# A change to a kernel

A Trainium2 kernel in raw Bass. Each change is traced through the code before it is run; then its result is given, and at the end why.

## The inputs

The reference program's inputs, by name, type and shape:

~~~text
L0_attn_x: float32 [2, 1024, 256]
L0_attn_Wq: float32 [256, 256]
L0_attn_bq: float32 [256]
L0_attn_Wk: float32 [256, 64]
L0_attn_bk: float32 [64]
L0_attn_Wv: float32 [256, 64]
L0_attn_bv: float32 [64]
L0_attn_Wo: float32 [256, 256]
L0_attn_bo: float32 [256]
L0_ffn_w_gate: int8 [256, 1024]
L0_ffn_w_up: int8 [256, 1024]
L0_ffn_w_down: int8 [1024, 256]
L0_ffn_s_gate: float32 [1024]
L0_ffn_s_up: float32 [1024]
L0_ffn_s_down: float32 [256]
L1_attn_Wq: float32 [256, 2048]
L1_attn_Wk: float32 [256, 2048]
L1_attn_Wv: float32 [256, 2048]
L1_attn_Wa: float32 [256, 16]
L1_attn_ba: float32 [16]
L1_attn_Wb: float32 [256, 16]
L1_attn_bb: float32 [16]
L1_attn_Wg: float32 [256, 2048]
L1_attn_Wo: float32 [2048, 256]
L1_attn_conv_q_w: float32 [2048, 1, 4]
L1_attn_conv_q_b: float32 [2048]
L1_attn_conv_k_w: float32 [2048, 1, 4]
L1_attn_conv_k_b: float32 [2048]
L1_attn_conv_v_w: float32 [2048, 1, 4]
L1_attn_conv_v_b: float32 [2048]
L1_attn_ln_w: float32 [128]
L1_attn_ln_b: float32 [128]
L1_ffn_up_weight: float32 [1024, 256]
L1_ffn_down_weight: float32 [256, 1024]
L1_ffn_up_scale: float32 [1024]
L1_ffn_down_scale: float32 [256]
L1_ffn_output_scale: float32 [1]
~~~

## The kernel

This version passes the check below. Parts that the changes do not touch are left out, as marked.

~~~python
from contextlib import ExitStack, contextmanager
import numpy as np
import concourse.bass as bass
from concourse import mybir
F32 = mybir.dt.float32
BF16 = mybir.dt.bfloat16
ALU = mybir.AluOpType
ACT = mybir.ActivationFunctionType
AX = mybir.AxisListType
B, T, E = 2, 1024, 256
P = 128
NT = B * T // P
TB = T // P
KE = E // P
TOK = B * T
HQ, HKV, D = 32, 8, 8
G = HQ // HKV
BIG = -1.0e30
HALF = 512
EPS = 1e-5
@contextmanager
def phase(nc):
    before = nc.snapshot_sems()
# ... lines 24 to 27 left out
class Loop:
    def __init__(self):
        self.i = 0
    def at(self, n, per):
        return n + self.i * per
def load_and_project(nc, ps, x_tok, cst, dram, w, later):
    with phase(nc) as ctx:
        sb = lambda n, s, d=F32: ctx.enter_context(nc.sbuf_tensor(n, s, d))
        sem = lambda n: nc.alloc_semaphore(n)
        xT = sb("p_xT", [P, KE, TOK])
# ... lines 38 to 51 left out
        ident, v_aug = cst["ident"], cst["v_aug"]
        x_in, w_in = sem("p_x_in"), sem("p_w_in")
# ... lines 54 to 58 left out
        low, stored = sem("p_low"), [sem("p_stored0"), sem("p_stored1")]
# ... lines 60 to 203 left out
def attention(nc, ps, y_tok, cst, dram):
    with phase(nc) as ctx:
        sb = lambda n, s, d=F32: ctx.enter_context(nc.sbuf_tensor(n, s, d))
        sem = lambda n: nc.alloc_semaphore(n)
        ident, identb, neg_qk, neg_kq, v_aug = (cst[n] for n in ("ident", "identb", "neg_qk", "neg_kq", "v_aug"))
# ... lines 209 to 226 left out
        high, rest, mid, rest2, low = (sem(f"a_{n}") for n in ("high", "rest", "mid", "rest2", "low"))
# ... lines 228 to 289 left out
        def _(sp):
            lp = Loop()
            def load(dst_q, dst_k, u, arrived):
                b, kv = u // HKV, u % HKV
                for j in range(len(Q_PARTS)):
                    sp.dma_start(dst_q[j * D:(j + 1) * D, :, :],
                                 dram["q"][Q_PARTS[j], bass.ds(kv * (G * D), G * D), bass.ds(b * T, T)]
                                 .rearrange("(g d) t -> d g t", d=D)).then_inc(arrived, 16)
                    sp.dma_start(dst_k[j * D:(j + 1) * D, :],
                                 dram["k"][K_PARTS[j], bass.ds(kv * D, D), bass.ds(b * T, T)]).then_inc(arrived, 16)
# ... lines 300 to 358 left out
        def _(pe):
            lp = Loop()
            n_item, n_step, n_pv, n_out = [0], [0], [0], [0]
            def item(it):
                kind, u, g, x = it
                p, bank = u % 2, S1 + n_item[0] % 2
# ... lines 365 to 379 left out
            def scores(u, s):
                j, g = s // G, s % G
                p, bank = u % 2, ST + 2 * (s % 2)
# ... lines 383 to 398 left out
            def products(u, j, half):
                p = u % 2
                first = half == 0 or j * P >= HALF
# ... lines 402 to 437 left out
        def _(act):
# ... lines 439 to 441 left out
            def exponentials(u, s):
# ... lines 443 to 447 left out
                bank = ST + 2 * (s % 2)
# ... lines 449 to 464 left out
        def _(dve):
# ... lines 466 to 469 left out
            def item(it):
                kind, u, g, x = it
                p, bank = u % 2, S1 + n_item[0] % 2
# ... lines 473 to 509 left out
class Norm:
    def __init__(self, nc, ctx, name, x_tok, cst):
        sb = lambda n, s, d=F32: ctx.enter_context(nc.sbuf_tensor(f"{name}_{n}", s, d))
        sem = lambda n: nc.alloc_semaphore(f"{name}_{n}")
        self.nc, self.x, self.pow_half = nc, x_tok, cst["pow_half"]
        self.tmp, self.st = sb("tmp", [P, BT, E]), sb("st", [P, BT, 6])
        self.mv, self.rs = sb("mv", [P, 2, BT, 2]), sb("rs", [P, 2, 2, BT])
        self.chain, self.links = sem("chain"), 0
        self.stats, self.eps_in, self.rstd, self.done = sem("stats"), sem("eps_in"), sem("rstd"), sem("normed")
    def link(self, dve, ins):
        self.links += 1
        ins.then_inc(self.chain, 1)
        dve.wait_ge(self.chain, self.links)
    def residual(self, dve, n, acc, scale, freed):
        nc, xs = self.nc, self.x[:, n * BT:(n + 1) * BT, :]
        if scale is None:
            ins = nc.vector.tensor_tensor(xs, acc, xs, ALU.add)
        else:
            self.link(dve, nc.vector.tensor_tensor(self.tmp[:], acc, scale.unsqueeze(1).to_broadcast([P, BT, E]), ALU.mult))
            ins = nc.vector.tensor_tensor(xs, self.tmp[:], xs, ALU.add)
# ... lines 530 to 559 left out
def output_projection(nc, ps, x_tok, y_tok, cst, w):
    with phase(nc) as ctx:
        sb = lambda n, s, d=F32: ctx.enter_context(nc.sbuf_tensor(n, s, d))
        sem = lambda n: nc.alloc_semaphore(n)
        yT = sb("o_yT", [P, 2, KE, HALF])
        wo, bo = sb("o_wo", [P, KE, E]), sb("o_bo", [P, E])
        w_in, biased = sem("o_w_in"), sem("o_biased")
        turned, evacuated, projected, freed = sem("o_turned"), sem("o_evacuated"), sem("o_projected"), sem("o_freed")
        norm = Norm(nc, ctx, "o", x_tok, cst)
        ident = cst["ident"]
# ... lines 570 to 625 left out
class Weights:
    def __init__(self, nc, ctx, t, w):
        sb = lambda n, s, d=F32: ctx.enter_context(nc.sbuf_tensor(f"{t}_{n}", s, d))
        self.t, self.w, self.n_up = t, w, w["up"].shape[0]
        self.arrived, self.count = ctx.enter_context(nc.semaphore(f"{t}_w_in")), 0
# ... lines 631 to 642 left out
        for dst, src in loads:
            sp.dma_start(dst, src).then_inc(self.arrived, 16)
        self.count = 16 * len(loads)
def feed_forward(nc, ps, x_tok, cst, w, gated, out=None):
    t, NU = w.t, w.n_up
    with phase(nc) as ctx:
        sb = lambda n, s, d=F32: ctx.enter_context(nc.sbuf_tensor(f"{t}_{n}", s, d))
        sem = lambda n: nc.alloc_semaphore(f"{t}_{n}")
        xT, x_rest = sb("xT", [P, KE, HALF]), sb("x_rest", [P, KE, HALF])
# ... lines 652 to 662 left out
        ident = cst["ident"]
# ... lines 664 to 716 left out
        def _(act):
# ... lines 718 to 721 left out
            def high_x(n):
# ... lines 723 to 727 left out
                for k in range(KE):
# ... lines 729 to 731 left out
                    nc.scalar.activation(xp[:, n % 2, 0, k, :], xT[:, k, :], ACT.Copy).then_inc(x_high, 1)
# ... lines 733 to 749 left out
            for n in range(BLK):
                for c in range(NC):
# ... lines 752 to 757 left out
                    if gated:
                        nc.scalar.activation(h1[:, m % 2], ps[:, UP + 2 * (m % 2), :], ACT.Silu, scale=w.up_scale[:, 0, c:c + 1]).then_inc(act_done, 1)
                    else:
                        nc.scalar.activation(h[:, m % DEEP], ps[:, UP + 2 * (m % 2), :], ACT.Relu, scale=w.up_scale[:, 0, c:c + 1]).then_inc(h_ready, 1)
# ... lines 762 to 777 left out
        def _(dve):
            dve.wait_ge(w.arrived, w.count)
            if not gated:
                nc.vector.tensor_scalar(wu[:, 0], w.up[:, 0], 0.0, None, ALU.is_lt).then_inc(neg, 1)
                nc.vector.tensor_scalar(wd[:], w.down, 0.0, None, ALU.is_lt).then_inc(neg, 1)
                nc.vector.tensor_scalar(w.down_scale[:], w.down_scale[:], w.out_scale[:, 0:1], None, ALU.mult).then_inc(folded, 1)
# ... lines 784 to 786 left out
            def rest_x(n):
                for k in range(KE):
# ... lines 789 to 791 left out
                    nc.vector.tensor_tensor(x_rest[:, k, :], xT[:, k, :], xp[:, n % 2, 0, k, :], ALU.subtract).then_inc(x_left, 1)
# ... lines 793 to 805 left out
            def low(m):
# ... lines 807 to 815 left out
            for n in range(BLK):
                for c in range(NC):
                    m = n * NC + c
                    if gated:
# ... lines 820 to 822 left out
                        nc.vector.scalar_tensor_tensor(h[:, m % DEEP], ps[:, UP + 2 * (m % 2) + 1, :], w.up_scale[:, 1, c:c + 1],
                                                       h1[:, m % 2], ALU.mult, ALU.mult).then_inc(h_ready, 1)
# ... lines 825 to 846 left out
            close(BLK - 1)
            norm.statistics(dve, BLK - 1, freed)
            norm.normalise(dve, BLK - 1)
H, DK = 16, 128
# ... lines 851 to 858 stand in the diff
    bias = np.stack([g[f"L1_attn_conv_{n}_b"].reshape(H, DK) for n in "kqv"])
    par = np.concatenate([conv.transpose(1, 2, 0, 3).reshape(H, DK, 12), bias.transpose(1, 2, 0),
                          np.zeros((H, DK, 1), np.float32)], 2)
    rows, cols = np.arange(P)[:, None], np.arange(P)[None, :]
# ... lines 863 to 887 stand in the diff
        logits, zs, mags, exps, lns, las, chain = (sem(n) for n in ("logits", "zs", "mags", "exps", "lns", "las", "chain"))
        sums, decays, ones_made = sem("sums"), sem("decays"), sem("ones_made")
        ident, upto, above, below = cst["ident"], cst["upto"], cst["above"], cst["below"]
        NG = NT // 4 * KE
        block = ctx.enter_context(nc.Block())
        by_unit = lambda t: t.rearrange("p (b c) h -> p b h c", b=B)
        @block.sync
# ... lines 895 to 900 stand in the diff
        @block.tensor
        def _(pe):
            for g in range(NG):
# ... lines 904 to 911 left out
            pe.wait_ge(w_in, 32)
            for n in range(NT):
                for k in range(KE):
# ... lines 915 to 920 stand in the diff
            for n, m in enumerate((above, upto, below, ones)):
                nc.tensor.matmul(ps[:, 4 + n, 0:HUNITS * TB], m[:], flat, start=True, stop=True).then_inc(sums, 1)
        @block.scalar
        def _(act):
            for g in range(0, NG, 2):
                act.wait_ge(turned, g + 1)
# ... lines 927 to 933 stand in the diff
            for n in range(4):
                nc.scalar.activation(gl[:, n, :], ps[:, 4 + n, 0:HUNITS * TB], ACT.Exp).then_inc(decays, 1)
        @block.vector
        def _(dve):
            n = [0]
            def link(ins):
                n[0] += 1
                ins.then_inc(chain, 1)
                dve.wait_ge(chain, n[0])
            for g in range(1, NG, 2):
                dve.wait_ge(turned, g + 1)
                nc.vector.tensor_copy(xT[:, g % KE, g // KE * HALF:(g // KE + 1) * HALF], ps[:, g % 2, :]).then_inc(out_d, 1)
            dve.wait_ge(w_in, 32)
            dve.wait_ge(logits, 1)
            nc.vector.tensor_tensor(z[:], ps[:, 2, :].rearrange("p (n h) -> p n h", h=2 * H),
                                    bab[:].unsqueeze(1).to_broadcast([P, NT, 2 * H]), ALU.add).then_inc(zs, 1)
            dve.wait_ge(zs, 1)
            nc.vector.scalar_tensor_tensor(mag[:], z[:, :, 0:H], -1.0, z[:, :, 0:H], ALU.mult, ALU.max).then_inc(mags, 1)
            dve.wait_ge(exps, 2)
# ... lines 953 to 998 stand in the diff
        tn = sb("tn", [64, TB, 64])
        y2 = sb("y2", [P, TB, 64])
        tt = two("tt", [P, TB, P])
# ... lines 1002 to 1004 left out
        o_g = two("o_g", [P, T])
        st6, mv, ve, rs = sb("st6", [P, 2, TB, 6]), sb("mv", [P, TB, 2]), sb("ve", [P, TB]), sb("rs", [P, TB])
        c_in, c_made = nc.alloc_semaphore("d_c_in"), nc.alloc_semaphore("d_c_made")
# ... lines 1008 to 1024 stand in the diff
        PROJ, RING, INV, KS, QS = 0, 2, 4, 6, 7
        LV = 2 * len(LEVELS)
        LOOPED = (HUNITS - 4) // 2
# ... lines 1028 to 1046 stand in the diff
        late += [(PLACES["turn_v"], ("v_turn", 0)), (PLACES["turn_v"] + 0.01, ("v_turn", 1)), (PLACES["turn_k"], ("k_turn", 0)), (PLACES["turn_k"] + 0.001, ("k_turn", 1))]
        scan = spread([("scan", c, k) for c in range(TB) for k in range(3)], PLACES["scan"], PLACES["scan_end"])
        post = [(PLACES["stats"], ("stats",))] + spread([("norm", 0), ("norm", 1)], PLACES["norm"], PLACES["norm"] + 0.02)
        post += spread([("o_turn", 0), ("o_turn", 1)], PLACES["turn_o"], PLACES["turn_o"] + 0.03)
# ... lines 1051 to 1056 left out
        class Engine:
# ... lines 1058 to 1060 left out
            def wait(self, name, n, k):
                s, count, start = SEM[name]
                self.eng.wait_ge(s, self.lp.at(n * count + k + start, 2 * count))
            def passed(self):
                self.eng.sem_inc(past[self.eng], 1)
            def walk(self, do):
                def steps(lst, base):
                    for n, s in lst:
                        if s[0] in do:
                            do[s[0]](n, n + base, *s[1:])
                steps([(0, s) for _, s in sorted(early)], 0)
                steps(stage((0, late), (1, early)), 0)
                steps(stage((0, scan), (1, late), (2, early)), 0)
                with self.eng.Fori(0, LOOPED) as i:
                    self.lp.i = i
                    steps(stage((0, post), (1, scan), (2, late), (3, early)), i * 2)
                    steps(stage((1, post), (2, scan), (3, late), (4, early)), i * 2)
                self.lp.i = LOOPED - 1
                for parts in (((2, post), (3, scan), (4, late), (5, early)), ((3, post), (4, scan), (5, late)), ((4, post), (5, scan)), ((5, post),)):
                    steps(stage(*parts), 2 * (LOOPED - 1))
        inc = lambda ins, name: ins.then_inc(SEM[name][0], 1)
        @block.sync
        def _(sp):
# ... lines 1084 to 1090 stand in the diff
                             a["dw"][bass.ds(h, 1)].rearrange("o p k i d -> (o p) (k i d)")).then_inc(w_in[p], 16)
                sp.dma_start(par[p][:], a["dpar"][bass.ds(h, 1)].rearrange("o p n -> (o p) n")).then_inc(w_in[p], 16)
            def ahead(n, u):
                E_.wait("silu", n, 3)
                fetch(n % 2, u + 2)
            def fetch_gate(p, u):
                sp.dma_start(wg[p][:].rearrange("p k d -> p (k d)"),
                             a["dwg"][bass.ds(u % H, 1)].rearrange("o p k d -> (o p) (k d)")).then_inc(wg_in[p], 16)
            def ahead_gate(n, u):
                E_.wait("gproj", n, 2)
                fetch_gate(n % 2, u + 2)
            def fetch_wo(p, u):
                sp.dma_start(wo[p][:], a["wo1"].rearrange("(h p) n -> h p n", p=P)[bass.ds(u % H, 1)].rearrange("o p n -> (o p) n")).then_inc(wo_in[p], 16)
# ... lines 1104 to 1122 stand in the diff
            for n in range(2, 4):
                ahead_wo(n, HUNITS - 6 + n)
        @block.gpsimd
# ... lines 1126 to 1173 stand in the diff
            W = E_.wait
            pe.sem_inc(SEM["pw"][0], 2 * TB)
            pe.sem_inc(SEM["o_turned"][0], 4)
            pe.sem_inc(SEM["outp"][0], 8)
            def ring(reader):
                n = len(E_.ring)
                if n >= 2:
                    W(*E_.ring[n - 2])
                E_.ring.append(reader)
                return RING + n % 2
            def proj(n, u, i, h):
                p = n % 2
                if i == 0 and h == 0:
                    pe.wait_ge(w_in[p], E_.lp.at(32 * (n // 2 + 1), 32))
# ... lines 1188 to 1195 left out
            def gate_(n, u, h):
                bank = ring(("graw", n, h + 1))
                if h == 0:
                    pe.wait_ge(wg_in[n % 2], E_.lp.at(16 * (n // 2 + 1), 16))
                for k in range(KE):
# ... lines 1201 to 1215 stand in the diff
                    last = nc.tensor.transpose(ps[:, bank, c * P:(c + 1) * P], kq[n % 2][:, 4 * j + c, 0, :], ident[:])
                inc(last, "k_turned")
            def v_turn(n, u, j):
                bank = ring(("v_tok", n, j + 1))
# ... lines 1220 to 1223 left out
            def packed(h, lhs, rhs):
                for c in range(h * TB // 2, (h + 1) * TB // 2):
                    for q in range(NQ):
                        r = slice(q * QB, (q + 1) * QB)
                        last = nc.tensor.matmul(ps[r, INV + h, c * QB:(c + 1) * QB], lhs(c, r), rhs[r, c, :], start=True, stop=True)
# ... lines 1229 to 1235 stand in the diff
                E_.passed()
                inc(packed(h, lambda c, r: ap[n % 2][r, c, 0, r], tp), "y")
            def z(n, u, l, h):
                W("ym", n, 2 * l + h + 1)
# ... lines 1240 to 1249 left out
            def z64(n, u):
# ... lines 1251 to 1265 left out
            def z128(n, u):
# ... lines 1267 to 1297 left out
                    inc(nc.tensor.matmul(ps[:, QS, 0:P], ap[p][:, c, 1, :], w_sb[:], start=True, stop=True), "pw")
            def o_turn(n, u, j):
                bank = ring(("affine", n, j + 1))
# ... lines 1301 to 1304 left out
            def out(n, u, q):
                bank = ring(("added", n, q + 1))
                if q == 0:
                    pe.wait_ge(wo_in[n % 2], E_.lp.at(16 * (n // 2 + 1), 16))
                W("gated", n, q // 2 + 1)
                for t in range(2):
# ... lines 1311 to 1317 stand in the diff
        def _(act):
            E_ = Engine(act)
            W = E_.wait
            def raw_(n, u, i, h):
# ... lines 1322 to 1325 left out
                inc(nc.scalar.activation(raw[i][:, c], ps[:, PROJ + h, :], ACT.Copy), "raw")
            def gate_(n, u, h):
                bank = RING + len(E_.ring) % 2
                E_.ring.append(0)
# ... lines 1330 to 1343 stand in the diff
            def v_turn(n, u, j):
                bank = RING + len(E_.ring) % 2
                E_.ring.append(0)
                W("v_turned", n, j + 1)
                W("pw", n - 2, TB)
                inc(nc.scalar.activation(vtok[n % 2][:, 4 * j:4 * j + 4, :].rearrange("p c d -> p (c d)"), ps[:, bank, :], ACT.Copy), "v_tok")
            def diag(n, u):
# ... lines 1351 to 1360 left out
            def z64(n, u):
# ... lines 1362 to 1366 left out
            def z128(n, u):
# ... lines 1368 to 1376 left out
            def o_turn(n, u, j):
                bank = RING + len(E_.ring) % 2
                E_.ring.append(0)
                W("o_turned", n, j + 1)
                W("gated", n - 1, j + 1)
                inc(nc.scalar.activation(o_aff[:, j * HALF:(j + 1) * HALF], ps[:, bank, :], ACT.Identity, bias=ln2[:, 1:2],
# ... lines 1383 to 1390 stand in the diff
            E_ = Engine(dve)
            W = E_.wait
            dve.sem_inc(SEM["o"][0], 1)
            dve.sem_inc(SEM["gated"][0], 4)
            dve.sem_inc(SEM["added"][0], 4)
            nc.vector.memset(ps[:, INV, :], 0.0).then_inc(c_made, 1)
            def conv(n, u, i, m):
                d, j = m + 1, 2 - m
                if m == 0:
# ... lines 1400 to 1428 stand in the diff
                W("k_turned", n, j + 1)
                inc(nc.vector.tensor_tensor(ktok[n % 2][:, 4 * j:4 * j + 4, :], ps[:, bank, :].rearrange("p (c d) -> p c d", d=P),
                                            ss[n % 2][:, S_BGC, 4 * j:4 * j + 4].unsqueeze(2).to_broadcast([P, 4, P]), ALU.mult), "k_tok")
            def v_turn(n, u, j):
# ... lines 1433 to 1439 stand in the diff
                    r = slice(q * QB, (q + 1) * QB)
                    inc(nc.vector.tensor_tensor(ttp[r, cs], ap[n % 2][r, cs, 0, r], first[r].unsqueeze(1).to_broadcast([QB, TB // 2, QB]),
                                                ALU.mult), "first")
                W("first", n, (h + 1) * NQ)
                inc(nc.vector.tensor_tensor(ttp[:, cs], ttp[:, cs], eye[:].unsqueeze(1).to_broadcast([P, TB // 2, QB]), ALU.add), "ttp0")
            def first_(n, u):
# ... lines 1446 to 1452 left out
                inc(nc.vector.tensor_tensor(ym[:, cs], half_of(h), low[:, l].unsqueeze(1).to_broadcast([P, TB // 2, QB]), ALU.mult), "ym")
# ... lines 1454 to 1456 left out
                inc(nc.vector.tensor_tensor(tp[:, cs], tp[:, cs], half_of(h), ALU.subtract), "tp")
# ... lines 1458 to 1461 left out
                inc(nc.vector.tensor_copy(ym[:], v), "ym")
# ... lines 1463 to 1465 left out
            def scan_(n, u, c, part):
# ... lines 1467 to 1471 left out
                elif part == 2:
                    if c < TB - 1:
# ... lines 1474 to 1476 left out
                        else:
                            ins = nc.vector.scalar_tensor_tensor(state[:], state[:], ss[p][:, S_GC, c:c + 1], ps[:, KS, 0:P], ALU.mult, ALU.add)
# ... lines 1479 to 1483 left out
                    else:
                        W("qs_out", n, c)
                        ins = nc.vector.tensor_tensor(o_sb[p][:, c, :], ps[:, QS, 0:P], os_[c % 2][:], ALU.add)
# ... lines 1487 to 1489 left out
            def stats(n, u):
# ... lines 1491 to 1506 left out
            def out(n, u, q):
                bank = RING + len(E_.ring) % 2
                E_.ring.append(0)
                xs = x_tok[:, bass.ds((u // H) * TB + 2 * q, 2), :]
# ... lines 1511 to 1519 stand in the diff
        norm = Norm(nc, ctx, "w", x_tok, cst)
        block = ctx.enter_context(nc.Block())
        @block.sync
        def _(sp):
# ... lines 1524 to 1532 left out
                if n >= 1:
                    norm.normalise(dve, n - 1)
            norm.normalise(dve, BLK - 1)
def delta_layer(nc, ps, x_tok, cst, a):
# ... lines 1537 to 1544 stand in the diff
    freqs = (np.float32(10000.0) ** (-(np.float32(2.0) * np.arange(D // 2, dtype=np.float32)) / np.float32(D))).astype(np.float32)
    theta = (pos * freqs[np.arange(P) % (D // 2)][:, None]).astype(np.float32)
    sign = np.where(np.arange(P) % D < D // 2, -1.0, 1.0).astype(np.float32)[:, None]
    return {
# ... lines 1549 to 1554 left out
def build(nc, a, out):
    ctx = ExitStack()
    with ctx:
        sb = lambda n, s, d=F32: ctx.enter_context(nc.sbuf_tensor(n, s, d))
        ps = ctx.enter_context(nc.psum_tensor("ps", [P, 8, HALF], F32))
        x_tok = sb("x_tok", [P, NT, E])
        cst = {"ident": sb("ident", [P, P]), "identb": sb("identb", [P, P], BF16), "neg_qk": sb("neg_qk", [P, P], BF16),
               "neg_kq": sb("neg_kq", [P, P], BF16), "pow_half": sb("pow_half", [P, 8]), "above": sb("above", [P, P]),
               "upto": sb("upto", [P, P]), "below": sb("below", [P, P])}
        scratch = {"x": a["x"].rearrange("(n p) c -> n p c", p=P),
                   "q": nc.dram_tensor("scratch_q", [3, HQ * D, TOK], BF16).ap(),
                   "k": nc.dram_tensor("scratch_k", [3, HKV * D, TOK], BF16).ap()}
        o = out.rearrange("(n p) c -> n p c", p=P)
        cst["in"], cst["in_n"] = ctx.enter_context(nc.semaphore("c_in")), 64
        made = ctx.enter_context(nc.semaphore("c_made"))
        with nc.Block() as block:
# ... lines 1571 to 1578 left out
            def _(dve):
                dve.wait_ge(cst["in"], cst["in_n"])
                nc.vector.tensor_copy(cst["identb"][:], cst["ident"][:]).then_inc(made, 1)
                nc.vector.tensor_scalar(cst["neg_qk"][:], cst["above"][:], BIG, None, ALU.mult).then_inc(made, 1)
                nc.vector.tensor_scalar(cst["neg_kq"][:], cst["upto"][:], -BIG, BIG, ALU.mult, ALU.add).then_inc(made, 1)
        first_ffn = ExitStack()
        w0 = Weights(nc, first_ffn, "g", {"up": a["f0_up"], "down": a["f0_down"], "up_scale": a["f0_us"], "down_scale": a["f0_ds"]})
        with ExitStack() as layer:
            cst["v_aug"] = layer.enter_context(nc.sbuf_tensor("v_aug", [P, NT, HKV, VW], F32))
            for name, shape in (("q1", [P, G, T]), ("k1", [P, T]), ("q2", [P, G, T]), ("k2", [P, T])):
                cst[name] = [layer.enter_context(nc.sbuf_tensor(f"{name}_{p}", shape, BF16)) for p in range(2)]
# ... lines 1590 to 1601 left out
        feed_forward(nc, ps, x_tok, cst, w1, False, out=o)
# ... lines 1603 to 1629 left out
~~~

## The check

Each version is built for the chip and then run in the instruction-level simulator with its race detector on. The run must end, and the outputs must be finite and agree with the reference within bounds. A version can fail by a data race, a semaphore race, a deadlock, NaN or inf, wrong values, a read of memory that it has not written, or a refusal by the build. The simulator fills memory that was never written with NaN and refuses most reads of bytes that still belong to an earlier tile. The race detector takes semaphore waits and drains, with what follows from them, as order. Queue order serves between TensorE's matmuls and transposes, except in the row-tile case below; on another engine it does not order a compute instruction's write after an earlier compute instruction's read, whatever the distance. It also counts as data races, when nothing orders them, two engines on one PSUM bank and 32-partition quadrant, reads included; two matmuls from different row tiles of one tiling mode into one bank and quadrant; and two Pool instructions in which different Q7 cores both read or both write the same 16 partitions, the cores being counted from each operand's start partition. A wait on an engine's compute instruction covers its earlier compute instructions. Most reads of SBUF or PSUM bytes last written under another tensor's name are refused, padding included.

## Change 1, to the kernel above

~~~diff
--- before.py
+++ after.py
@@ -851,8 +851,10 @@
 HUNITS = B * H
 QB = 32
 LEVELS = (2, 4, 8, 16)
-S_LA, S_BETA, S_NGEX, S_G, S_BGC, S_GC = range(6)
-NS = 6
+S_BETA, S_NGEX, S_G, S_BGC, S_GC = range(5)
+NS = 5
+KK = 1.0 / DK
+W1 = P + 1
 def delta_inputs(g):
     w = np.stack([g["L1_attn_" + n].reshape(KE, P, H, DK) for n in ("Wk", "Wq", "Wv", "Wg")])
     conv = np.stack([g[f"L1_attn_conv_{n}_w"].reshape(H, DK, 4) for n in "kqv"])
@@ -863,25 +865,24 @@
     r, c = np.arange(P)[:, None] % QB, np.arange(QB)[None, :]
     low = [((r // n) % 2 == 1) & (c // n == r // n - 1) for n in LEVELS]
     first = (r % 2 == 0) & (c == r + 1)
-    half = 0.5 * np.ones((1, 16), np.float32)
-    half[0, 0:4] = half[0, 12] = 0.5 * DK ** -0.5
     return {
         "dw": w[:3].transpose(3, 2, 1, 0, 4), "dwg": w[3].transpose(2, 1, 0, 3), "dpar": par, "wab": np.concatenate([g["L1_attn_Wa"], g["L1_attn_Wb"]], 1),
         "bab": np.concatenate([g["L1_attn_ba"], g["L1_attn_bb"]]), "ln": np.stack([g["L1_attn_ln_w"], g["L1_attn_ln_b"]], 1),
         "wo1": g["L1_attn_Wo"],
-        "c_half": half.astype(np.float32),
         "c_below": (rows > cols).astype(np.float32),
         "c_low": np.stack(low, 1).astype(np.float32),
         "c_first": -first.astype(np.float32),
         "c_eye": (r == c).astype(np.float32),
     }
-def delta_scalars(nc, ps, x_tok, xT, sc, cst, a):
+def delta_scalars(nc, ps, x_tok, xT, sc, cst, a, alpha_rows):
     with phase(nc) as ctx:
         sb = lambda n, s, d=F32: ctx.enter_context(nc.sbuf_tensor(f"e_{n}", s, d))
         sem = lambda n: nc.alloc_semaphore(f"e_{n}")
         wab, bab, ones = sb("wab", [P, KE, 2 * H]), sb("bab", [P, 2 * H]), sb("ones", [P, P])
         z, mag, em, ln1 = sb("z", [P, NT, 2 * H]), sb("mag", [P, NT, H]), sb("em", [P, NT, H]), sb("ln1", [P, NT, H])
-        eb, eb1 = sb("eb", [P, NT, H]), sb("eb1", [P, NT, H])
+        eb, eb1 = sb("eb", [P, NT, 2 * H]), sb("eb1", [P, NT, 2 * H])
+        al, alT = sb("al", [P, HUNITS * TB]), sb("alT", [P, 2, P])
+        al_made, al_turned, al_out, al_stored = sem("al_made"), sem("al_turned"), sem("al_out"), sem("al_stored")
         gl = sb("gl", [P, 4, HUNITS * TB])
         la = sb("la", [P, HUNITS, TB])
         w_in, turned, out_a, out_d = sem("w_in"), sem("turned"), sem("out_a"), sem("out_d")
@@ -895,6 +896,9 @@
         def _(sp):
             sp.dma_start(wab[:], a["wab"].rearrange("(k p) n -> p k n", p=P)).then_inc(w_in, 16)
             sp.dma_start(bab[:], a["bab"].partition_broadcast(P)).then_inc(w_in, 16)
+            sp.wait_ge(al_out, 2)
+            sp.dma_start(alpha_rows.rearrange("(j p) t -> p j t", p=P), alT[:]).then_inc(al_stored, 16)
+            sp.wait_ge(al_stored, 16)
         @block.gpsimd
         def _(pool):
             nc.gpsimd.memset(ones[:], 1.0).then_inc(ones_made, 1)
@@ -915,6 +919,9 @@
                     last = nc.tensor.matmul(ps[:, 2, n * 2 * H:(n + 1) * 2 * H], xT[:, k, n * P:(n + 1) * P], wab[:, k, :],
                                             start=(k == 0), stop=(k == KE - 1))
             last.then_inc(logits, 1)
+            pe.wait_ge(al_made, B)
+            for j in range(2):
+                nc.tensor.transpose(ps[:, 3, j * P:(j + 1) * P], al[:, j * P:(j + 1) * P], ident[:]).then_inc(al_turned, 1)
             pe.wait_ge(las, B)
             pe.wait_ge(ones_made, 1)
             flat = la[:].rearrange("p u c -> p (u c)")
@@ -927,7 +934,7 @@
                 nc.scalar.activation(xT[:, g % KE, g // KE * HALF:(g // KE + 1) * HALF], ps[:, g % 2, :], ACT.Copy).then_inc(out_a, 1)
             act.wait_ge(mags, 1)
             nc.scalar.activation(em[:], mag[:], ACT.Exp, scale=-1.0).then_inc(exps, 1)
-            nc.scalar.activation(eb[:], z[:, :, H:2 * H], ACT.Exp, scale=-1.0).then_inc(exps, 1)
+            nc.scalar.activation(eb[:], z[:], ACT.Exp, scale=-1.0).then_inc(exps, 1)
             act.wait_ge(exps, 1)
             nc.scalar.activation(ln1[:], em[:], ACT.Ln, bias=1.0).then_inc(lns, 1)
             act.wait_ge(sums, 4)
@@ -953,46 +960,49 @@
             link(nc.vector.tensor_scalar(eb1[:], eb[:], 1.0, None, ALU.add))
             link(nc.vector.reciprocal(eb[:], eb1[:]))
             for b in range(B):
-                link(nc.vector.tensor_copy(sc[:, b * H:(b + 1) * H, S_BETA, :], by_unit(eb[:])[:, b]))
+                nc.vector.tensor_copy(al[:].rearrange("p (u c) -> p u c", c=TB)[:, b * H:(b + 1) * H, :], by_unit(eb[:, :, 0:H])[:, b]).then_inc(al_made, 1)
+            for b in range(B):
+                link(nc.vector.tensor_scalar(sc[:, b * H:(b + 1) * H, S_BETA, :], by_unit(eb[:, :, H:2 * H])[:, b], KK, None, ALU.mult))
             dve.wait_ge(lns, 1)
             for b in range(B):
                 nc.vector.scalar_tensor_tensor(la[:, b * H:(b + 1) * H, :], by_unit(z[:, :, 0:H])[:, b], 0.0, by_unit(ln1[:])[:, b],
                                                ALU.min, ALU.subtract).then_inc(las, 1)
             dve.wait_ge(las, B)
-            link(nc.vector.tensor_copy(sc[:, :, S_LA, :], la[:]))
+            for j in range(2):
+                dve.wait_ge(al_turned, 2)
+                nc.vector.tensor_copy(alT[:, j, :], ps[:, 3, j * P:(j + 1) * P]).then_inc(al_out, 1)
             dve.wait_ge(decays, 4)
             u = lambda t: t.rearrange("p (u c) -> p u c", c=TB)
-            link(nc.vector.tensor_scalar(sc[:, :, S_NGEX, :], u(gl[:, 0]), -1.0, None, ALU.mult))
-            link(nc.vector.tensor_copy(sc[:, :, S_G, :], u(gl[:, 1])))
-            link(nc.vector.tensor_tensor(sc[:, :, S_BGC, :], u(gl[:, 2]), sc[:, :, S_BETA, :], ALU.mult))
+            link(nc.vector.tensor_scalar(sc[:, :, S_NGEX, :], u(gl[:, 0]), -KK, None, ALU.mult))
+            link(nc.vector.tensor_scalar(sc[:, :, S_G, :], u(gl[:, 1]), KK, None, ALU.mult))
+            link(nc.vector.scalar_tensor_tensor(sc[:, :, S_BGC, :], u(gl[:, 2]), 1.0 / KK, sc[:, :, S_BETA, :], ALU.mult, ALU.mult))
             link(nc.vector.tensor_copy(sc[:, :, S_GC, :], u(gl[:, 3])))
 PLACES = {
-    "load": 0.0427, "first_proj": 0.04, "proj_step": 0.25, "second_half": 0.0727, "tap": 0.1516, "conv": 0.1646, "conv_step": 0.04, "tanh": 0.25,
+    "load": 0.0427, "first_proj": 0.04, "proj_step": 0.25, "second_half": 0.0727, "tap": 0.1516, "conv": 0.1646, "conv_step": 0.04,
     "silu_end": 0.0906, "pair_end": 0.2877, "mask_0": 0.26, "mask_1": 0.4215, "inverse": 0.44, "join": 0.75, "join_end": 0.9848,
     "gate": 0.5, "gate_end": 0.8, "turn_v": 0.7624, "turn_k": 0.99,
     "scan": 0.0, "scan_end": 0.988,
     "stats": 0.0013, "norm": 0.0973, "turn_o": 0.1226, "out": 0.2, "out_end": 0.3676,
 }
-def delta_heads(nc, ps, x_tok, xT, sc, cst, a):
+def delta_heads(nc, ps, x_tok, xT, sc, cst, a, alpha_rows):
     with phase(nc) as ctx:
         sb = lambda n, s, d=F32: ctx.enter_context(nc.sbuf_tensor(f"d_{n}", s, d))
         two = lambda n, s: [sb(f"{n}{p}", s) for p in range(2)]
         SEM = {}
         def sem(name, count, start=0):
             SEM[name] = (nc.alloc_semaphore("d_" + name), count, start)
-        ident, identb, neg_kq, upto, below = (cst[n] for n in ("ident", "identb", "neg_kq", "upto", "below"))
-        half, low, first, eye = sb("half", [P, 16]), sb("low", [P, len(LEVELS), QB]), sb("first", [P, QB]), sb("eye", [P, QB])
+        ident = cst["ident"]
+        low, first, eye = sb("low", [P, len(LEVELS), QB]), sb("first", [P, QB]), sb("eye", [P, QB])
         ln, ln2 = sb("ln", [P, 2]), sb("ln2", [P, 2])
         w, wg = two("w", [P, KE, 3, DK]), two("wg", [P, KE, DK])
         wo = two("wo", [P, E])
-        par, par2 = two("par", [P, 16]), two("par2_", [P, 16])
+        par = two("par", [P, 16])
         ss = two("ss", [P, NS, TB])
-        raw, acc, th = ([sb(f"{n}{i}", [P, T]) for i in range(3)] for n in ("raw", "acc", "th"))
+        raw, acc = ([sb(f"{n}{i}", [P, T]) for i in range(3)] for n in ("raw", "acc"))
         kq = two("kq", [P, TB, 2, P])
         vT = sb("vT", [P, T])
         gate = two("gate", [P, T])
-        seg = two("seg", [P, P])
-        dec = two("dec", [P, P + 1])
+        abc, eyeb, dec = two("abc", [P, TB, W1]), sb("eyeb", [P, TB, W1]), sb("dec", [P, TB, W1])
         ap = two("ap", [P, TB, 2, P])
         ktok, vtok = two("ktok", [P, TB, P]), two("vtok", [P, TB, P])
         tp, ttp, ym = (sb(n, [P, TB, QB]) for n in ("tp", "ttp", "ym"))
@@ -1008,17 +1018,18 @@
         w_in = [nc.alloc_semaphore(f"d_w_in{p}") for p in range(2)]
         wg_in = [nc.alloc_semaphore(f"d_wg_in{p}") for p in range(2)]
         wo_in = [nc.alloc_semaphore(f"d_wo_in{p}") for p in range(2)]
+        al_in = [nc.alloc_semaphore(f"d_al_in{p}") for p in range(2)]
         past = {eng: nc.alloc_semaphore(f"d_past{n}") for n, eng in enumerate((nc.tensor, nc.vector, nc.gpsimd))}
         for name, count, start in (
-                ("proj", 6, 0), ("gproj", 2, 0), ("pair", 8, 0), ("k_turned", 2, 0), ("v_turned", 2, 0), ("y", 9, 0), ("z", 9, 0), ("y2", 1, 0),
+                ("proj", 6, 0), ("gproj", 2, 0), ("pair", 4, 0), ("k_turned", 2, 0), ("v_turned", 2, 0), ("y", 9, 0), ("z", 9, 0), ("y2", 1, 0),
                 ("z2", 1, 0), ("ks", 7, 0), ("qs", 7, 0), ("w", 8, 0), ("pw", 8, 16), ("s", 7, 0),
                 ("o_turned", 2, 4), ("outp", 4, 8),
-                ("raw", 6, 0), ("graw", 2, 0), ("tanh", 3, 0), ("dec", 8, 0), ("v_tok", 2, 0), ("diag", 6, 0), ("off64", 3, 0), ("off128", 1, 0),
+                ("raw", 6, 0), ("graw", 2, 0), ("silu", 3, 0), ("v_tok", 2, 0), ("diag", 6, 0), ("off64", 3, 0), ("off128", 1, 0),
                 ("qs_out", 7, 0), ("w_out", 8, 0), ("affine", 2, 0),
-                ("conv", 9, 0), ("silu", 3, 0), ("ap", 8, 0), ("ap_a", 8, 0), ("k_tok", 2, 0), ("tp", 9, 0), ("ttp", 8, 0), ("ym", 9, 0),
+                ("conv", 9, 0), ("dec", 1, 0), ("ap", 4, 0), ("k_tok", 2, 0), ("tp", 9, 0), ("ttp", 8, 0), ("ym", 9, 0),
                 ("first", 8, 0), ("ttp0", 2, 0), ("y2_out", 1, 0), ("r", 7, 0), ("state", 7, 0), ("o", 8, 1), ("stats", 8, 0), ("mv", 1, 0), ("normed", 2, 0),
                 ("gated", 2, 4), ("added", 4, 4),
-                ("par", 1, 0), ("ss", 1, 0), ("tap", 3, 0), ("seg", 8, 0),
+                ("ss", 1, 0), ("eyeb", 1, 0), ("tap", 3, 0),
                 ("ve", 1, 0), ("rs", 1, 0)):
             sem(name, count, start)
         block = ctx.enter_context(nc.Block())
@@ -1028,19 +1039,18 @@
         NQ = P // QB
         def spread(steps, t0, t1):
             return [(t0 + (t1 - t0) * n / len(steps), s) for n, s in enumerate(steps)]
-        early = [(PLACES["load"], ("load",))]
+        early = []
         for i in range(3):
             t0 = PLACES["first_proj"] + PLACES["proj_step"] * i
             early += [(t0, ("proj", i, 0)), (t0 + 0.001, ("raw", i, 0)), (t0 + PLACES["second_half"], ("proj", i, 1)), (t0 + PLACES["second_half"] + 0.001, ("raw", i, 1)),
                       (t0 + PLACES["tap"], ("tap", i))]
             early += [(t0 + PLACES["conv"] + PLACES["conv_step"] * m, ("conv", i, m)) for m in range(3)]
-            early += [(t0 + PLACES["tanh"], ("tanh", i))]
         inverse = [("first",)]
         for l in range(len(LEVELS)):
             inverse += [("level", l)]
         joined = [("diag",), ("y64",), ("z64",), ("y128",), ("z128",)]
-        late = spread([("scalars",), ("silu", 0), ("silu", 1), ("silu", 2)], 0.0, PLACES["silu_end"])
-        late += spread([(k, c) for c in range(TB) for k in ("seg", "pair")], PLACES["silu_end"], PLACES["pair_end"])
+        late = spread([("scalars",), ("silu", 0), ("silu", 1), ("silu", 2), ("decay",)], 0.0, PLACES["silu_end"])
+        late += spread([("pair", m) for m in range(TB // 2)], PLACES["silu_end"], PLACES["pair_end"])
         late += spread(inverse, PLACES["inverse"], PLACES["join"]) + spread(joined, PLACES["join"], PLACES["join_end"])
         late += [(PLACES["mask_0"], ("mask", 0)), (PLACES["mask_1"], ("mask", 1))]
         late += spread([("gate", 0), ("gate", 1)], PLACES["gate"], PLACES["gate_end"])
@@ -1084,7 +1094,6 @@
             E_ = Engine(sp)
             for dst, name in ((low, "c_low"), (first, "c_first"), (eye, "c_eye"), (ln, "ln")):
                 sp.dma_start(dst[:], a[name]).then_inc(c_in, 16)
-            sp.dma_start(half[:], a["c_half"].rearrange("o n -> (o n)").partition_broadcast(P)).then_inc(c_in, 16)
             def fetch(p, u):
                 h = u % H
                 sp.dma_start(w[p][:].rearrange("p k i d -> p (k i d)"),
@@ -1104,19 +1113,26 @@
             def ahead_wo(n, u):
                 E_.wait("outp", n, 4)
                 fetch_wo(n % 2, u + 2)
+            def fetch_alpha(p, u):
+                sp.dma_start(abc[p][:, :, 1:], alpha_rows[bass.ds(u * TB, TB), :].partition_broadcast(P)).then_inc(al_in[p], 16)
+            def ahead_alpha(n, u):
+                E_.wait("dec", n, 1)
+                fetch_alpha(n % 2, u + 2)
             fetch(0, 0)
             fetch(1, 1)
             for p in range(2):
+                fetch_alpha(p, p)
                 fetch_gate(p, p)
                 fetch_wo(p, p)
-            ahead(0, 0)
-            ahead_gate(0, 0)
-            ahead(1, 1)
-            ahead_gate(1, 1)
+            for n in range(2):
+                ahead(n, n)
+                ahead_alpha(n, n)
+                ahead_gate(n, n)
             with sp.Fori(0, LOOPED) as i:
                 E_.lp.i = i
                 for n in range(2):
                     ahead(n + 2, i * 2 + n + 2)
+                    ahead_alpha(n + 2, i * 2 + n + 2)
                     ahead_wo(n, i * 2 + n)
                     ahead_gate(n + 2, i * 2 + n + 2)
             E_.lp.i = LOOPED - 1
@@ -1126,48 +1142,41 @@
         def _(pool):
             E_ = Engine(pool)
             W = E_.wait
-            def load(n, u):
-                p = n % 2
-                pool.wait_ge(w_in[p], E_.lp.at(32 * (n // 2 + 1), 32))
-                if n >= 2:
-                    W("conv", n - 2, 9)
-                inc(nc.gpsimd.tensor_tensor(par2[p][:], par[p][:], half[:], ALU.mult), "par")
             def scalars(n, u):
                 p = n % 2
                 W("pw", n - 2, TB)
                 inc(nc.gpsimd.tensor_copy(ss[p][:], sc[:, bass.ds(u, 1)].rearrange("p o k c -> p (o k) c")), "ss")
+                W("ss", n, 1)
+                if n >= 1:
+                    W("dec", n - 1, 1)
+                inc(nc.gpsimd.tensor_tensor(eyeb[:, :, 1:], ident[:].unsqueeze(1).to_broadcast([P, TB, P]),
+                                            ss[p][:, S_BETA, :].unsqueeze(2).to_broadcast([P, TB, P]), ALU.mult), "eyeb")
             def tap(n, u, i):
-                W("par", n, 1)
+                p = n % 2
+                if i == 0:
+                    pool.wait_ge(w_in[p], E_.lp.at(32 * (n // 2 + 1), 32))
                 W("raw", n, 2 * i + 2)
                 if n >= 1:
                     W("silu", n - 1, i + 1)
                 E_.passed()
-                inc(nc.gpsimd.tensor_scalar(acc[i][:], raw[i][:], par2[n % 2][:, 4 * i + 3:4 * i + 4],
-                                            par2[n % 2][:, 12 + i:13 + i], ALU.mult, ALU.add), "tap")
-            def segs(n, u, c):
-                if c == 0:
-                    W("ss", n, 1)
-                if c >= 2:
-                    W("pair", n, c - 1)
-                elif n >= 1:
-                    W("pair", n - 1, TB + c - 1)
-                E_.passed()
-                inc(nc.gpsimd.tensor_scalar(seg[c % 2][:], below[:], ss[n % 2][:, S_LA, c:c + 1], None, ALU.mult), "seg")
+                inc(nc.gpsimd.tensor_scalar(acc[i][:], raw[i][:], par[p][:, 4 * i + 3:4 * i + 4],
+                                            par[p][:, 12 + i:13 + i], ALU.mult, ALU.add), "tap")
             def stats(n, u):
                 W("mv", n, 1)
                 E_.passed()
-                inc(nc.gpsimd.tensor_scalar(ve[:], mv[:, :, 1], EPS, None, ALU.add), "ve")
+                inc(nc.gpsimd.tensor_scalar(ve[:], mv[:, :, 1], EPS * KK, None, ALU.add), "ve")
                 W("ve", n, 1)
                 inc(nc.gpsimd.tensor_tensor(rs[:], ve[:], cst["pow_half"][:, 0:TB], ALU.pow), "rs")
                 W("rs", n, 1)
             for p in range(2):
-                nc.gpsimd.memset(dec[p][:, 0:1], 0.0).then_inc(c_made, 1)
+                nc.gpsimd.memset(abc[p][:, :, 0:1], 0.0).then_inc(c_made, 1)
                 nc.gpsimd.memset(tt[p][:], 0.0).then_inc(c_made, 1)
             nc.gpsimd.memset(tn[:], 0.0).then_inc(c_made, 1)
-            pool.wait_ge(c_in, 80)
+            nc.gpsimd.memset(eyeb[:, :, 0:1], 0.0).then_inc(c_made, 1)
+            pool.wait_ge(c_in, 64)
             nc.gpsimd.tensor_scalar(ln2[:], ln[:], 0.5, None, ALU.mult).then_inc(c_made, 1)
-            pool.wait_ge(c_made, 7)
-            E_.walk({"load": load, "scalars": scalars, "tap": tap, "seg": segs, "stats": stats})
+            pool.wait_ge(c_made, 8)
+            E_.walk({"scalars": scalars, "tap": tap, "stats": stats})
         @block.tensor
         def _(pe):
             E_ = Engine(pe)
@@ -1201,15 +1210,14 @@
                     last = nc.tensor.matmul(ps[:, bank, :], wg[n % 2][:, k, :], xT[:, k, bass.ds((u // H) * T + h * HALF, HALF)],
                                             start=(k == 0), stop=(k == KE - 1))
                 inc(last, "gproj")
-            def pair(n, u, c):
-                bank = ring(("ap", n, c + 1))
-                if c == 0:
+            def pair(n, u, m):
+                bank = ring(("ap", n, m + 1))
+                if m == 0:
                     W("silu", n, 2)
-                kqc = kq[n % 2][:, c]
-                nc.tensor.matmul(ps[:, bank, 0:2 * P], kqc[:, 0, :], kqc.rearrange("p i t -> p (i t)"), start=True, stop=True)
-                W("seg", n, c + 1)
-                nc.tensor.matmul(ps[:, bank, 2 * P:3 * P], seg[c % 2][:], upto[:], start=True, stop=False)
-                inc(nc.tensor.matmul(ps[:, bank, 2 * P:3 * P], identb[:], neg_kq[:], start=False, stop=True), "pair")
+                for i in range(2):
+                    kqc = kq[n % 2][:, 2 * m + i]
+                    last = nc.tensor.matmul(ps[:, bank, 2 * i * P:2 * (i + 1) * P], kqc[:, 0, :], kqc.rearrange("p i t -> p (i t)"), start=True, stop=True)
+                inc(last, "pair")
             def k_turn(n, u, j):
                 bank = ring(("k_tok", n, j + 1))
                 for c in range(4):
@@ -1229,7 +1237,7 @@
                 return last
             def y(n, u, l, h):
                 if l == 0 and h == 0:
-                    W("ap", n, TB)
+                    W("ap", n, TB // 2)
                     if n >= 1:
                         W("off128", n - 1, 1)
                 W("tp", n, max(1, 2 * l + h))
@@ -1311,7 +1319,7 @@
                     last = nc.tensor.matmul(ps[:, bank, t * E:(t + 1) * E], o_g[n % 2][:, (2 * q + t) * P:(2 * q + t + 1) * P], wo[n % 2][:],
                                             start=True, stop=True)
                 inc(last, "outp")
-            pe.wait_ge(c_made, 7)
+            pe.wait_ge(c_made, 8)
             E_.walk({"proj": proj, "gate": gate_, "pair": pair, "k_turn": k_turn, "v_turn": v_turn, "y": y, "z": z, "y64": y64, "z64": z64,
                      "y128": y128, "z128": z128, "scan": scan_, "o_turn": o_turn, "out": out})
         @block.scalar
@@ -1330,14 +1338,18 @@
                 W("gproj", n, h + 1)
                 W("gated", n - 2, 2)
                 inc(nc.scalar.activation(gate[n % 2][:, h * HALF:(h + 1) * HALF], ps[:, bank, :], ACT.Tanh, scale=0.5), "graw")
-            def tanh(n, u, i):
+            def silu(n, u, i):
                 W("conv", n, 3 * i + 3)
-                if n >= 1:
-                    W("silu", n - 1, i + 1)
-                inc(nc.scalar.activation(th[i][:], acc[i][:], ACT.Tanh, scale=(float(DK) ** 0.5 if i == 0 else 1.0)), "tanh")
-            def pair(n, u, c):
-                W("pair", n, c + 1)
-                inc(nc.scalar.activation(dec[c % 2][:, 1:P + 1], ps[:, RING + len(E_.ring) % 2, 2 * P:3 * P], ACT.Exp), "dec")
+                if i == 0:
+                    W("pw", n - 2, TB)
+                if i == 2:
+                    if n >= 1:
+                        W("v_turned", n - 1, 2)
+                    dst, src = vT[:], acc[i][:]
+                else:
+                    dst, src = kq[n % 2][:, :, i, :], acc[i][:].rearrange("p (c t) -> p c t", t=P)
+                inc(nc.scalar.activation(dst, src, ACT.Silu), "silu")
+            def pair(n, u, m):
                 E_.ring.append(0)
             def k_turn(n, u, j):
                 E_.ring.append(0)
@@ -1383,8 +1395,9 @@
                                          scale=ln2[:, 0:1]), "affine")
             def out(n, u, q):
                 E_.ring.append(0)
-            act.wait_ge(c_made, 7)
-            E_.walk({"raw": raw_, "gate": gate_, "tanh": tanh, "pair": pair, "k_turn": k_turn, "v_turn": v_turn, "diag": diag, "z64": z64, "z128": z128,
+            nc.scalar.preload_act_table(ACT.Silu)
+            act.wait_ge(c_made, 8)
+            E_.walk({"raw": raw_, "gate": gate_, "silu": silu, "pair": pair, "k_turn": k_turn, "v_turn": v_turn, "diag": diag, "z64": z64, "z128": z128,
                      "scan": scan_, "o_turn": o_turn, "out": out})
         @block.vector
         def _(dve):
@@ -1400,29 +1413,24 @@
                     W("tap", n, i + 1)
                 else:
                     W("conv", n, 3 * i + m)
-                inc(nc.vector.scalar_tensor_tensor(acc[i][:, d:T], raw[i][:, 0:T - d], par2[n % 2][:, 4 * i + j:4 * i + j + 1],
+                inc(nc.vector.scalar_tensor_tensor(acc[i][:, d:T], raw[i][:, 0:T - d], par[n % 2][:, 4 * i + j:4 * i + j + 1],
                                                    acc[i][:, d:T], ALU.mult, ALU.add), "conv")
             def gate_(n, u, h):
                 E_.ring.append(0)
-            def silu(n, u, i):
-                W("tanh", n, i + 1)
-                if i == 0:
-                    W("pw", n - 2, TB)
-                if i == 2:
-                    if n >= 1:
-                        W("v_turned", n - 1, 2)
-                    dst, t_, a_ = vT[:], th[i][:], acc[i][:]
-                else:
-                    dst = kq[n % 2][:, :, i, :]
-                    t_, a_ = (v[i][:].rearrange("p (c t) -> p c t", t=P) for v in (th, acc))
-                inc(nc.vector.scalar_tensor_tensor(dst, t_, 1.0, a_, ALU.add, ALU.mult), "silu")
-            def pair(n, u, c):
+            def decay(n, u):
+                dve.wait_ge(al_in[n % 2], E_.lp.at(16 * (n // 2 + 1), 16))
+                W("eyeb", n, 1)
+                flat = lambda t: t[:].rearrange("p c t -> p (c t)")
+                inc(nc.vector.tensor_tensor_scan(flat(dec), flat(abc[n % 2]), flat(eyeb), 0.0, ALU.mult, ALU.add), "dec")
+            def pair(n, u, m):
                 bank = RING + len(E_.ring) % 2
                 E_.ring.append(0)
-                W("dec", n, c + 1)
-                beta = ss[n % 2][:, S_BETA, c:c + 1]
-                inc(nc.vector.scalar_tensor_tensor(ap[n % 2][:, c, 0, :], ps[:, bank, 0:P], beta, dec[c % 2][:, 0:P], ALU.mult, ALU.mult), "ap_a")
-                inc(nc.vector.scalar_tensor_tensor(ap[n % 2][:, c, 1, :], ps[:, bank, P:2 * P], beta, dec[c % 2][:, 1:P + 1], ALU.mult, ALU.mult), "ap")
+                W("pair", n, m + 1)
+                if m == 0:
+                    W("dec", n, 1)
+                d = dec[:, 2 * m:2 * m + 2, 0:P]
+                both = bass.AP(d.tensor, d.offset, [[TB * W1, P], [W1, 2], [1, 2], [1, P]])
+                inc(nc.vector.tensor_tensor(ap[n % 2][:, 2 * m:2 * m + 2], ps[:, bank, :].rearrange("p (c i t) -> p c i t", c=2, i=2), both, ALU.mult), "ap")
             def k_turn(n, u, j):
                 bank = RING + len(E_.ring) % 2
                 E_.ring.append(0)
@@ -1433,7 +1441,7 @@
                 E_.ring.append(0)
             def mask(n, u, h):
                 cs = slice(h * TB // 2, (h + 1) * TB // 2)
-                W("ap_a", n, (h + 1) * TB // 2)
+                W("ap", n, (h + 1) * TB // 4)
                 if n >= 1:
                     W("off128", n - 1, 1)
                 for q in range(NQ):
@@ -1511,9 +1519,9 @@
                 W("outp", n, q + 1)
                 W("added", n - 1, q + 1)
                 inc(nc.vector.tensor_tensor(xs, xs, ps[:, bank, :].rearrange("p (i c) -> p i c", c=E), ALU.add), "added")
-            dve.wait_ge(c_made, 7)
-            dve.wait_ge(c_in, 80)
-            E_.walk({"conv": conv, "gate": gate_, "silu": silu, "pair": pair, "k_turn": k_turn, "v_turn": v_turn, "mask": mask, "first": first_, "y": y, "z": z,
+            dve.wait_ge(c_made, 8)
+            dve.wait_ge(c_in, 64)
+            E_.walk({"conv": conv, "gate": gate_, "decay": decay, "pair": pair, "k_turn": k_turn, "v_turn": v_turn, "mask": mask, "first": first_, "y": y, "z": z,
                      "y64": y64, "y128": y128, "scan": scan_, "stats": stats, "norm": norm, "o_turn": o_turn, "out": out})
 def closing_norm(nc, x_tok, cst, later):
     with phase(nc) as ctx:
@@ -1537,8 +1545,9 @@
     with ExitStack() as ctx:
         sb = lambda n, s: ctx.enter_context(nc.sbuf_tensor(n, s, F32))
         xT, sc = sb("x1T", [P, KE, TOK]), sb("sc", [P, HUNITS, NS, TB])
-        delta_scalars(nc, ps, x_tok, xT, sc, cst, a)
-        delta_heads(nc, ps, x_tok, xT, sc, cst, a)
+        alpha_rows = nc.dram_tensor("scratch_alpha", [HUNITS * TB, P], F32).ap()
+        delta_scalars(nc, ps, x_tok, xT, sc, cst, a, alpha_rows)
+        delta_heads(nc, ps, x_tok, xT, sc, cst, a, alpha_rows)
 def constants():
     rows, cols = np.arange(P)[:, None], np.arange(P)[None, :]
     pos = np.arange(1, T + 1, dtype=np.float32)[None, :]
~~~

### Trace

1. The hunks, in order.
 - Constants: `S_LA` goes, so NS=5. KK=1/128 and W1=129 appear.
 - `c_half` goes.
 - `delta_scalars`: eb and eb1 double in width. `al`, `alT` and four semaphores are added, with transposes into PSUM bank 3 and a store to `alpha_rows`. The sc columns are rescaled.
 - `delta_heads`: `half`, `par2`, `th` and `seg` go. `abc`, `eyeb` and a single `dec` come in. Counts: pair 4, ap 4, dec 1, eyeb 1, `al_in` x2.
 - The schedule loses load, tanh and seg, and gains decay. There are four pair steps.
 - SP gains `fetch_alpha`. Pool builds eyeb. PE pair fills one bank with two chunks. ACT does Silu. DVE does the scan and one product per pair. `c_made` is 8 and `c_in` is 64.

2. `delta_scalars` order. DVE links the reciprocal, then issues two copies into `al`, each adding to `al_made`. PE waits `al_made, B` = 2, then transposes columns 0:128 and 128:256 into bank 3. The printed uses of this phase are banks 0, 1, 2 and 4 to 7, so bank 3 is its own. DVE evacuates after `dve.wait_ge(al_turned, 2)`, so both transposes are complete before a read. Could PE and DVE wait on each other? DVE raises `las` before it waits for `al_turned`, and PE's transposes need only `al_made`, so there is no cycle.

3. The store. SP waits `al_out, 2`, writes rows (j p), and waits `al_stored, 16`, the full DMA count that the Trainium skill requires before landed data may be relied on. Row index u*8+c matches `alpha_rows[bass.ds(u * TB, TB), :]`. The later loads are issued on SP after that wait. `eb` now holds sigmoid of all 32 columns: 0:H gives alpha, H:2H gives beta. ACT reads `z[:]` after `mags`, and mags follows `zs`.

4. Recurrence. Flattened, each chunk has 129 columns. Column 0 has abc=0 and eyeb=0, which resets the state to 0. Column 1+t is alpha_t*previous + beta_s*[s=t]. So dec[s,1+t] is beta_s times the product of alpha over s<r<=t, and zero for t<s. The old seg/exp form gave the same with beta applied separately. The product reads dec at 0:128 for i=0 and 1:129 for i=1. The pattern `[[TB * W1, P], [W1, 2], [1, 2], [1, P]]` has partition step 1032, one row of dec. The last element read for m=3 is 7*129+128=1031, inside the row. It has three free dimensions, which fits the three 3-D patterns the Trainium skill gives for tensor_tensor. Only one input is in PSUM.

5. Are the scalings consistent? k is now larger by sqrt(128). ap0 = k'k'*beta/128 is unchanged. ap1 is smaller by sqrt(128). ktok uses gl2*(1/KK)*(beta*KK) = gl2*beta, so the state grows by sqrt(128). KS grows by 128, undone by `-KK` in NGEX. QS grows by sqrt(128), and G*KK leaves it smaller by sqrt(128), like ap1. The output variance is therefore scaled by 1/128, and `EPS * KK` matches. The values agree.

6. `c_made`: DVE memset 1, abc and tt 4, tn 1, eyeb 1, ln2 1, giving 8. `c_in`: four DMAs, 64. Column 0 of abc is set by Pool while the first `fetch_alpha` may be landing, but the DMA writes `1:` only, so the bytes differ. DVE reads both after `c_made` 8 and `al_in`.

7. `abc` reuse. `ahead_alpha` waits `dec` n before loading u+2 into the same slot. `al_in` expects 16 at n=0,1, 32 at n=2,3, and rises by 16 each loop trip. With LOOPED=14, the last load is u=13*2+1+2+2=31, the last unit. No load is missing or extra. SP's new wait follows `silu` of the same unit and precedes gproj in the stage, so SP does not stall out of turn.

8. `eyeb` reuse. Pool waits `dec, n-1` before rewriting it, and DVE waits `eyeb, n`. Pool's own read of ss after its write is covered by `W("ss", n, 1)`. The ss rewrite at n+2 waits for pw n, which follows eyeb n through dec, ap and PE.

9. `dec` is a single buffer, written by DVE at n+1 and read by DVE pairs at n. Queue order does not order a write after an earlier read there. Does any wait stand between? `mask(n, 1)` waits `W("ap", n, 4)` on DVE at place 0.4215, and decay n+1 comes in the next stage. All four reads are covered. Scan to product is covered by `W("dec", n, 1)`.

10. Silu moved to ACT. kq waits pw n-2, vT waits v_turned n-1, and acc waits conv 3i+3. Tap's overwrite of acc waits `silu, n-1, i+1`. DVE loses the pw wait of its old silu step. Does its write of ap[n%2] still follow PE's old reads? pair n waits PE, PE waits `silu, n, 2`, and ACT had waited pw n-2, so yes. DVE's own old mask reads are closed by `W("first", ...)`.

11. par is now read directly. Pool waits `w_in` at i=0, and DVE's conv follows tap. The reload waits `silu` 3, which follows all nine conv steps. The removed load step leaves no reader of par2 in the printed lines.

12. PSUM ring. Entries per unit become 2+4+2+2+2+4=16, even, and every engine appends at pair, ACT included. At a stage end the last two entries are the two k_turn steps, in prologue and loop alike, so the loop-back waits stay shifted by two units. pair writes 0:256 and 256:512 with start=True and nothing accumulates across them, so clearing written bits is harmless. `inc(last, "pair")` covers both. ACT no longer reads this bank.

13. Counts. y waits ap 4 and mask waits 2 and 4, for chunks 0:4 and 0:8. Pair m=1 sits at about 0.14, before mask 0 at 0.26. Left-out lines could hold an old ap count; nothing printed shows one.

14. Space in heads: removed 12288+64+128+1024+1032+64; added 8256+4128+4128. sc shrinks by 1024, so growth is under 1 KiB. `preload_act_table` and the broadcast of a two-dimensional row block are builder calls, and the Trainium skill does not name `preload_act_table`.

15. Weighing. No certain fault was found. The riskiest new access is the rewrite of single-buffered dec on DVE, closed by mask's wait for ap 4. What remains is builder acceptance of the hand-built pattern, the preload call, and unseen lines. The forecast is a pass.

Verdict before the run: it passes the check (chance of passing: 77 in 100).

### Result

The version passed the check. It also gave the right result on a Trainium2 chip.

## Why change 1 passed

A near version failed with a data race:

~~~text
PsumBankConflict: PSUM bank conflict (core 0): DVE READ(ps) and the earlier PE WRITE(ps) both use PSUM bank 3, partitions 0-31, and nothing orders them: the earlier instruction is PE instruction #4514 and engine DVE is only synchronized with PE instructions through #4513.
Prior Instruction I-5601 :  PE Matmult out=[dt.float32@ps_set+1664:[[4096, 128], [1, 128]]] in=[dt.float32@ident_set:[[128, 128], [1, 128]], dt.float32@e_al_set+128:[[256, 128], [1, 128]]] start_tensor_calc=True stop_tensor_calc=True is_transpose=True tile_size=(128, 128) tile_position=(0, 0)  update:S[e_al_turned]++1
[cut]
~~~

From that version to this one:

~~~diff
--- before.py
+++ after.py
@@ -970,5 +970,5 @@
             dve.wait_ge(las, B)
             for j in range(2):
-                dve.wait_ge(al_turned, j + 1)
+                dve.wait_ge(al_turned, 2)
                 nc.vector.tensor_copy(alT[:, j, :], ps[:, 3, j * P:(j + 1) * P]).then_inc(al_out, 1)
             dve.wait_ge(decays, 4)
~~~

The likeliest break was PSUM bank 3. Both transposes of `al` write it, `ps[:, 3, j * P:(j + 1) * P]`, at columns 0:128 and 128:256, and DVE then copies from it. The columns are disjoint, but the bank and the quadrants are the same. The Trainium skill's PSUM page gives the deciding rule: two engines must not be on one bank and quadrant at once, disjoint columns included. The check counts that pair as a race.

`dve.wait_ge(al_turned, 2)` holds DVE until the second transpose has also completed, before either copy starts.

The near version waited for `j + 1`. Its first copy needed one increment, so it was ordered only after the first transpose. The message fits: DVE is synchronized through #4513, and the earlier writer is #4514 at `ps_set+1664`. Since 1664 = 3*512 + 128, that is the j = 1 transpose. The DVE instruction is cut from the message; it is likely the j = 0 copy, which reads columns 0:128.

Waiting for 2 closes no cycle: PE's transposes need only `al_made`, which DVE raises earlier.

The full version ran right on a chip. The near version on a chip: not run.

The trace in hindsight. The forecast was right. Step 2 decided it: it quoted the wait for 2 and concluded both transposes are complete before a read. It did not say that the first copy needs the second transpose finished because they share a bank, and step 15 called `dec` the riskiest access instead. The space count recomputes: 14600 bytes removed, 16512 added, 1024 saved in `sc`, growth 888. Steps 13 and 15 left unseen lines open, and steps 14 and 15 left `preload_act_table`, the row broadcast and the hand-built pattern to the builder; the pass settles that these were accepted.

To carry over. When a change makes PE write two pieces into one PSUM bank and another engine evacuates them piece by piece, check that every read and every write of that bank and quadrant are ordered, by the first read waiting for the last write or by PE's later write waiting for the earlier read, even where the columns are disjoint.
